# Expert-row input buffers of the MoE phase: ring depth, SBUF layout and load/transpose semaphore counts

A Trainium2 kernel in raw Bass, reviewed for correctness before it was run.

## The reference

~~~python
import numpy as np
import jax
import jax.numpy as jnp
def _softmax(x, axis=-1):
    return jax.nn.softmax(x, axis=axis)
def _gelu(x):
    return jax.nn.gelu(x, approximate=True)
def _silu(x):
    return jax.nn.silu(x)
def _sigmoid(x):
    return jax.nn.sigmoid(x)
def _layernorm(x, axis=-1, eps=1e-05):
    m = jnp.mean(x, axis=axis, keepdims=True)
    v = jnp.var(x, axis=axis, keepdims=True)
    return (x - m) / jnp.sqrt(v + eps)
def _scatter_add(tgt, idx, src, axis=0):
    return tgt.at[idx].add(src)
def _segment_sum(src, seg, n):
    return jax.ops.segment_sum(src, seg, n)
kernel_name = 'mk_sandwich_d1_jaxref_r4_2c6490'
def setup_inputs(seed: int=0):
    np.random.seed(seed)
    _w = jnp.asarray
    def _L0_attn_setup():
        import jax, jax.numpy as jnp
        import numpy as np
        H = 16
        KVH = 4
        D = 128
        HID = 512
        EPS = 1e-06
        GROUPS = H // KVH
        def elu_plus_one(x):
            return jax.nn.elu(x) + 1.0
        def _repeat_kv(x, b, s):
            x = x.reshape(b, s, KVH, 1, D)
            x = jnp.broadcast_to(x, (b, s, KVH, GROUPS, D))
            return x.reshape(b, s, H * D)
        def _split_heads(x, b, s, nh):
            return x.reshape(b, s, nh, D).transpose(0, 2, 1, 3)
        key = jax.random.key(seed)
        ks = jax.random.split(key, 8)
        s = 0.02
        return {'hidden_states': jax.random.normal(ks[0], (2, 1024, HID), jnp.float32), 'Wq': jax.random.normal(ks[1], (H * D, HID), jnp.float32) * s, 'bq': jnp.zeros((H * D,), jnp.float32), 'Wk': jax.random.normal(ks[2], (KVH * D, HID), jnp.float32) * s, 'bk': jnp.zeros((KVH * D,), jnp.float32), 'Wv': jax.random.normal(ks[3], (KVH * D, HID), jnp.float32) * s, 'bv': jnp.zeros((KVH * D,), jnp.float32), 'Wo': jax.random.normal(ks[4], (HID, H * D), jnp.float32) * s}
    _L0_attn_in = _L0_attn_setup()
    def _L0_ffn_setup():
        import jax, jax.numpy as jnp
        import numpy as np
        E = 32
        K = 8
        H = 512
        F = 192
        B, S = (1, 256)
        def _moe(x, wg, w1, v1, w2):
            T = x.shape[0]
            logits = x @ wg.T
            scores = jax.nn.softmax(logits, axis=-1)
            weights, idx = jax.lax.top_k(scores, K)
            weights = weights / jnp.sum(weights, axis=-1, keepdims=True)
            flat_e = idx.reshape(-1)
            flat_t = jnp.repeat(jnp.arange(T), K)
            flat_w = weights.reshape(-1)
            order = jnp.argsort(flat_e)
            e_s = flat_e[order]
            t_s = flat_t[order]
            w_s = flat_w[order]
            group_sizes = jnp.bincount(e_s, length=E).astype(jnp.int32)
            xs = x[t_s]
            g = jax.lax.ragged_dot(xs, w1, group_sizes)
            u = jax.lax.ragged_dot(xs, v1, group_sizes)
            h = jax.nn.silu(g) * u
            ys = jax.lax.ragged_dot(h, w2, group_sizes)
            out = jnp.zeros((T, x.shape[1]), x.dtype).at[t_s].add(ys * w_s[:, None])
            return out
        key = jax.random.key(seed)
        k0, k1, k2, k3, k4 = jax.random.split(key, 5)
        scale = 0.02
        return {'hidden_states': jax.random.normal(k0, (B, S, H), jnp.float32), 'wg': jax.random.normal(k1, (E, H), jnp.float32) * scale, 'w1': jax.random.normal(k2, (E, H, F), jnp.float32) * scale, 'v1': jax.random.normal(k3, (E, H, F), jnp.float32) * scale, 'w2': jax.random.normal(k4, (E, F, H), jnp.float32) * scale}
    _L0_ffn_in = _L0_ffn_setup()
    _d = {'L0_attn_hidden_states': _L0_attn_in['hidden_states'], 'L0_attn_Wq': _L0_attn_in['Wq'], 'L0_attn_bq': _L0_attn_in['bq'], 'L0_attn_Wk': _L0_attn_in['Wk'], 'L0_attn_bk': _L0_attn_in['bk'], 'L0_attn_Wv': _L0_attn_in['Wv'], 'L0_attn_bv': _L0_attn_in['bv'], 'L0_attn_Wo': _L0_attn_in['Wo'], 'L0_ffn_wg': _L0_ffn_in['wg'], 'L0_ffn_w1': _L0_ffn_in['w1'], 'L0_ffn_v1': _L0_ffn_in['v1'], 'L0_ffn_w2': _L0_ffn_in['w2']}
    _x0 = _d['L0_attn_hidden_states']
    _d['L0_attn_hidden_states'] = jax.random.normal(jax.random.fold_in(jax.random.key(seed), 1), (2, 2048, 512), dtype=_x0.dtype)
    del _x0
    return _d
def reference(L0_attn_hidden_states, L0_attn_Wq, L0_attn_bq, L0_attn_Wk, L0_attn_bk, L0_attn_Wv, L0_attn_bv, L0_attn_Wo, L0_ffn_wg, L0_ffn_w1, L0_ffn_v1, L0_ffn_w2):
    def _L0_attn_ref(hidden_states, Wq, bq, Wk, bk, Wv, bv, Wo):
        import jax, jax.numpy as jnp
        import numpy as np
        H = 16
        KVH = 4
        D = 128
        HID = 512
        EPS = 1e-06
        GROUPS = H // KVH
        def elu_plus_one(x):
            return jax.nn.elu(x) + 1.0
        def _repeat_kv(x, b, s):
            x = x.reshape(b, s, KVH, 1, D)
            x = jnp.broadcast_to(x, (b, s, KVH, GROUPS, D))
            return x.reshape(b, s, H * D)
        def _split_heads(x, b, s, nh):
            return x.reshape(b, s, nh, D).transpose(0, 2, 1, 3)
        b, s, _ = hidden_states.shape
        q = hidden_states @ Wq.T + bq
        k = hidden_states @ Wk.T + bk
        v = hidden_states @ Wv.T + bv
        k = _repeat_kv(k, b, s)
        v = _repeat_kv(v, b, s)
        q = _split_heads(q, b, s, H)
        k = _split_heads(k, b, s, H)
        v = _split_heads(v, b, s, H)
        sq = elu_plus_one(q)
        sk = elu_plus_one(k)
        kv = jnp.einsum('bhsd,bhse->bhde', sk, v)
        qkv = jnp.einsum('bhsd,bhde->bhse', sq, kv)
        k_sum = sk.sum(axis=2)
        norm = jnp.einsum('bhsd,bhd->bhs', sq, k_sum)
        attn = qkv / (norm[..., None] + EPS)
        attn = attn.transpose(0, 2, 1, 3).reshape(b, s, H * D)
        return attn @ Wo.T
    def _L0_ffn_ref(hidden_states, wg, w1, v1, w2):
        import jax, jax.numpy as jnp
        import numpy as np
        E = 32
        K = 8
        H = 512
        F = 192
        B, S = (1, 256)
        def _moe(x, wg, w1, v1, w2):
            T = x.shape[0]
            logits = x @ wg.T
            scores = jax.nn.softmax(logits, axis=-1)
            weights, idx = jax.lax.top_k(scores, K)
            weights = weights / jnp.sum(weights, axis=-1, keepdims=True)
            flat_e = idx.reshape(-1)
            flat_t = jnp.repeat(jnp.arange(T), K)
            flat_w = weights.reshape(-1)
            order = jnp.argsort(flat_e)
            e_s = flat_e[order]
            t_s = flat_t[order]
            w_s = flat_w[order]
            group_sizes = jnp.bincount(e_s, length=E).astype(jnp.int32)
            xs = x[t_s]
            g = jax.lax.ragged_dot(xs, w1, group_sizes)
            u = jax.lax.ragged_dot(xs, v1, group_sizes)
            h = jax.nn.silu(g) * u
            ys = jax.lax.ragged_dot(h, w2, group_sizes)
            out = jnp.zeros((T, x.shape[1]), x.dtype).at[t_s].add(ys * w_s[:, None])
            return out
        Bb, Ss, Hh = hidden_states.shape
        x = hidden_states.reshape(Bb * Ss, Hh)
        out = _moe(x, wg, w1, v1, w2)
        return out.reshape(Bb, Ss, Hh)
    x = L0_attn_hidden_states
    x = x + _layernorm(_L0_attn_ref(_layernorm(x, axis=-1), L0_attn_Wq, L0_attn_bq, L0_attn_Wk, L0_attn_bk, L0_attn_Wv, L0_attn_bv, L0_attn_Wo), axis=-1)
    x = x + _layernorm(_L0_ffn_ref(_layernorm(x, axis=-1), L0_ffn_wg, L0_ffn_w1, L0_ffn_v1, L0_ffn_w2), axis=-1)
    return x
_drawn_inputs = setup_inputs
def setup_inputs(seed=0):
    import zlib
    import numpy as np
    out = dict(_drawn_inputs(seed))
    spreads = {'L0_attn_bq': (0.0, 2.0), 'L0_attn_bk': (0.0, 2.0), 'L0_attn_bv': (0.0, 0.1)}
    factors = {'L0_attn_Wq': 9.963}
    for name, (base, spread) in spreads.items():
        noise = np.random.default_rng([zlib.crc32(name.encode()), seed]).standard_normal(out[name].shape)
        drawn = base * np.exp(spread * noise) if base else spread * noise
        out[name] = jnp.asarray(drawn.astype(out[name].dtype))
    for name, factor in factors.items():
        out[name] = (out[name] * factor).astype(out[name].dtype)
    return out
~~~

## The kernel before

This version passed the check below.

Parts that the change does not touch are left out, as marked.

~~~python
import concourse.bass as bass
from concourse import mybir
from contextlib import ExitStack
BATCH, SEQ, HID = 2, 2048, 512
HEADS, KV_HEADS, HEAD_DIM = 16, 4, 128
EXPERTS, TOP_K, FFN = 32, 8, 192
P = 128
TOKENS = BATCH * SEQ
TILES = TOKENS // P
BATCH_TILES = SEQ // P
KC = HID // P
GROUP = HEADS // KV_HEADS
CHUNKS = HEADS // GROUP
ATTN_EPS, NORM_EPS = 1e-6, 1e-5
W_COL, ID_COL, ROW = HID, HID + EXPERTS, HID + EXPERTS + 4
PAIR = 2 * P
SPARE = 2 * P
PAGE = 2 * P
TRASH = TOKENS
UP = 2 * FFN
W13 = KC * UP
W2H, W2X = W13, W13 + HID
RAW_N = W13 + 2 * HID
LOW = RAW_N
W2L = LOW + W13
WSET = LOW + W13 + HID
PIECE = HID
LOW_PIECES, PIECES = 4, 5
WSETS = 4
PAGES = TOKENS * TOP_K // P + EXPERTS
EXTRA = PAGES
MAX_TILES = PAGES + 2
RING = 4
FSTEPS = TOKENS // PAIR
AHEAD = 4
FRING = 8
XRING = 14
FOUT = 4
YSLOTS = 4
def layer(nc, x_in, wkv_in, bq_in, bkv_in, wq_in, wo_in, wg_in, w13_in, w2_in, out):
    f32, f32r, i32, u32 = mybir.dt.float32, mybir.dt.float32r, mybir.dt.int32, mybir.dt.uint32
    ALU, ACT, AX = mybir.AluOpType, mybir.ActivationFunctionType, mybir.AxisListType
    sorted_dram = nc.dram_tensor("sorted_rows", ((PAGES + 1) * PAGE, ROW), f32, kind="Internal").ap()
    pages_dram = nc.dram_tensor("page_list", (TILES, EXPERTS, 2), f32, kind="Internal").ap()
    acc_dram = nc.dram_tensor("moe_sum", (TOKENS + SPARE, HID), f32, kind="Internal").ap()
    x2_dram = nc.dram_tensor("after_attention", (TOKENS, HID), f32, kind="Internal").ap()
    ctx = ExitStack()
    with ctx:
        def sb(name, shape, dt=f32):
            return ctx.enter_context(nc.sbuf_tensor(name, shape, dt))
        def sem(name):
            return ctx.enter_context(nc.semaphore(name))
        def wait(eng, s, v):
            if not (isinstance(v, int) and v <= 0):
                eng.wait_ge(s, v)
        def stand(eng):
            eng.sem_inc(s_stood, 1)
        WB = sb("WB", [P, 2 * KC * HEADS * HEAD_DIM + 2 * HEADS * HID], f32r)
        NQ, NM = KC * HEADS * HEAD_DIM, HEADS * HID
# ... lines 60 to 64 left out
        wkv_lo = m_lo[:, 0:KC * 2 * HID]
        XHF, XLF, SHF, SLF = [sb(name, [P, 2 * HID], f32r) for name in ("XH", "XL", "SH", "SL")]
        XH, XL, SH, SL = [t[:, :].rearrange("p (i k n) -> p i k n", i=2, k=KC) for t in (XHF, XLF, SHF, SLF)]
        RAW = sb("RAW", [P, RAW_N])
        raw2 = [RAW[:, 1024 * i:1024 * (i + 1)] for i in range(2)]
        YF = sb("Y", [P, 3 * HID + KV_HEADS * (HEAD_DIM + 1)])
        X = YF[:, 0:2 * HID].rearrange("p (i n) -> p i n", i=2)
        XN = YF[:, 2 * HID:3 * HID]
        LATE = sb("LATE", [P, RAW_N])
        XRES = LATE[:, 0:2 * HID].rearrange("p (i n) -> p i n", i=2)
        row = LATE[:, 2 * HID:4 * HID].rearrange("p (i n) -> p i n", i=2)
        ksum1 = LATE[:, 4 * HID:5 * HID]
        BIG = sb("BIG", [P, 4112])
        bkv = BIG[:, 0:1024]
        zk = BIG[:, 1024:1536]
        ek = BIG[:, 1536:2048]
        sk = BIG[:, 2048:3072].rearrange("p (i n) -> p i n", i=2)
        vx = BIG[:, 3072:3072 + 2 * KV_HEADS * (HEAD_DIM + 2)].rearrange("p (i h n) -> p i h n", i=2, h=KV_HEADS)
        z = BIG[:, 0:1024].rearrange("p (i n) -> p i n", i=2)
        e = BIG[:, 1024:2048].rearrange("p (i n) -> p i n", i=2)
        sqn = BIG[:, 2048:3072].rearrange("p (i n) -> p i n", i=2)
        prod = BIG[:, 3072:3584]
        on = BIG[:, 3584:4096]
        XR, SG, HX, TAIL = 0, 2 * ROW, 2 * ROW + 2 * FFN, ROW - W_COL
        WR = HX + 4 * P
        xr = BIG[:, XR:SG].rearrange("p (i n) -> p i n", i=2)
        hx = BIG[:, HX:WR].rearrange("p (i n) -> p i n", i=2)
        PADROW = WR + RING * TAIL
        padrow = BIG[:, PADROW:PADROW + 2 * ROW].rearrange("p (b n) -> p b n", b=2)
        COMPARE, COMPARES = PADROW + 2 * ROW, 3
        same = [BIG[:, COMPARE + i * MAX_TILES:COMPARE + (i + 1) * MAX_TILES] for i in range(COMPARES)]
        yb = X
        bq = sb("bq", [P, HEADS * HEAD_DIM])
        srow = sb("srow", [P, 2, ROW])
        kvs0 = sb("kvs0", [P, KV_HEADS * (HEAD_DIM + 1)])
        kvs1 = YF[:, 3 * HID:3 * HID + KV_HEADS * (HEAD_DIM + 1)]
        kvs = [t[:, :].rearrange("p (h n) -> p h n", h=KV_HEADS) for t in (kvs0, kvs1)]
        kvt = kvs0[:, 0:HID].rearrange("p (h n) -> p h n", h=KV_HEADS)
        x2t = kvt
        ksumb = [RAW[:, 2048:2048 + HID], ksum1]
        ident = sb("ident", [P, P])
        ones = sb("ones", [P, P])
        upper = sb("upper", [P, P])
        zero = row[:, 0, :]
        wg = sb("wg", [P, KC, EXPERTS])
        iota_e = sb("iota_e", [P, EXPERTS])
# ... lines 111 to 127 left out
        oh = sb("oh", [P, TOP_K, EXPERTS])
        msk = sb("msk", [P, EXPERTS])
        wun = ex
        wsum = sb("wsum", [P, 1])
        wrec = sb("wrec", [P, 1])
        rank = sb("rank", [P, EXPERTS])
        posf = sb("posf", [P, TOP_K])
        pos = sb("pos", [P, 2, TOP_K], u32)
        AT, ES = MAX_TILES + 2 + AHEAD, 4 * EXPERTS
        tn = bq[:, 0:ES].rearrange("p (i n) -> p i n", i=4)
        step = bq[:, ES:ES + 2 * EXPERTS].rearrange("p (i n) -> p i n", i=2)
        high_mark, low_mark = wg[:, 0, :], wg[:, 1, :]
        sign, keep = BIG[:, 4104:4106], BIG[:, 4106:4108]
        table = bq[0:1, 2 * ES:2 * ES + 4 * EXPERTS].bitcast(i32).rearrange("p (i n) -> p i n", i=4)
        words = bq[0:1, 7 * ES - EXPERTS:7 * ES]
        pair_n = bq[0:1, 3 * ES:3 * ES + 1].bitcast(i32)
        listed = bq[:, 3 * ES + 2:3 * ES + 2 + 2 * TILES // 4].rearrange("p (k j) -> p k j", j=2)
        at_listed = bq[:, 3 * ES + 32:3 * ES + 32 + TILES // 4]
        fours = bq[:, 3 * ES + 64:3 * ES + 64 + EXPERTS]
        iota_g = bq[:, 4 * ES:4 * ES + MAX_TILES]
        at_tile = bq[0:1, 7 * ES:7 * ES + 3 * AT].bitcast(i32).rearrange("p (i n) -> p i n", i=3)
        ti = ix8[:, 0:2].bitcast(i32)
        page0 = sb("page0", [P, EXPERTS])
        used = sb("used", [P, EXPERTS])
        need = sb("need", [P, EXPERTS])
# ... lines 153 to 157 left out
        odd = sb("odd", [P, 4])
        aidx = sb("aidx", [P, YSLOTS], i32)
        fa, fx = [WB[:, at:at + n * 2 * HID].bitcast(f32).rearrange("p (r j n) -> p r j n", r=n, j=2)
                  for at, n in ((0, FRING), (WSETS * WSET, XRING))]
        fn = BIG[:, 0:4096].rearrange("p (r j n) -> p r j n", r=FOUT, j=2)
        n = FRING * 2
        fbs = XRES[:, 0, 0:6 * n].rearrange("p (r j n) -> p r j n", r=FRING, j=2)
# ... lines 165 to 168 left out
        PS = ctx.enter_context(nc.psum_tensor("bank", [P, 8 * HID], f32))
        bank = [PS[:, i * HID:(i + 1) * HID] for i in range(8)]
        pt, pk, pv, pkv, pr = bank[0], bank[1:3], bank[3:5], bank[5:7], bank[7]
        pq, pst, po = bank[1:3], bank[3:5], bank[5:7]
        et, eu, eh, ed = bank[0:2], bank[2:4], bank[4:6], bank[6:8]
        ET, EU, EH, ED = 0, 2 * HID, 4 * HID, 6 * HID
        raws = [RAW, LATE]
# ... lines 176 to 193 left out
        s_x2, s_2bs, s_2mv, s_2ve, s_2rs, s_row = (sem("x2"), sem("x2_stats"), sem("x2_meanvar"), sem("x2_var_eps"),
                                                   sem("x2_rstd"), sem("row"))
        s_rt, s_x2t, s_lgt, s_lg, s_mx, s_nmx, s_ix, s_ixf = (sem("x2_transposed"), sem("x2t"), sem("logits"), sem("lg"),
                                                              sem("mx8"), sem("negmax"), sem("ix8"), sem("ixf"))
# ... lines 198 to 213 left out
        s_signs = sem("signs_ready")
        s_wr, s_T, s_exh, s_exl = sem("row_tails"), sem("e_transposed"), sem("e_high"), sem("e_low")
        s_U, s_sg, s_h = sem("e_up"), sem("e_silu"), sem("e_act")
        s_H, s_hh, s_hl = sem("e_act_transposed"), sem("e_act_high"), sem("e_act_low")
# ... lines 218 to 224 left out
        def pairs_of(lo, hi, eng, body):
            with eng.Fori(lo // 2, hi // 2) as p:
                body(2 * p, 0)
                body(2 * p + 1, 1)
        A_PLAN = [(0, 2), (2, 16), (16, 18), (18, 32)]
        B_PLAN = [(0, 6), (6, 16), (16, 20), (20, 30), (30, 36)]
        def run_a(eng, body):
            for lo, hi in A_PLAN:
                if hi - lo > 6:
                    pairs_of(lo, hi, eng, body)
                else:
                    for u in range(lo, hi):
                        body(u, u % 2)
        def run_b(eng, body):
            for lo, hi in B_PLAN:
                if hi - lo > 7:
                    pairs_of(lo, hi, eng, lambda t, s, b=lo // BATCH_TILES: body(t, s, b))
                else:
                    for t in range(lo, hi):
                        body(t, t % 2, min(t // BATCH_TILES, 1))
        def live(t, lag=0):
            return not isinstance(t, int) or 0 <= t - lag < TILES
        def each_expert(eng, row, body, rounds=((0, EXPERTS // WSETS - 1),)):
            eng.wait_ge(s_tabd, 1)
            def one(e, q, lo):
                word = eng.value_load(table[0:1, row, bass.ds(e, 1)], min_val=512 + 32768, max_val=8 * 32768 - 1)
                first, n, m = word & 511, (word >> 9) & 63, word >> 15
                body(e, q, first, n, m, lo)
                return first + n
            for lo, hi in rounds:
                with eng.Fori(lo, hi) as r:
                    for q in range(WSETS):
                        one(r * WSETS + q, q, lo)
            for e in range(WSETS * rounds[-1][1], EXPERTS):
                total = one(e, e % WSETS, rounds[-1][1])
            return total
        def at(base, parity, size, n):
            return bass.ds(parity * size + base, n)
        def load_weights(eng, e, i):
            to = raws[i]
            for part, src in ((to[:, 0:W13], w13_in[bass.ds(e, 1), :, :]), (to[:, W13:W13 + HID], w2_in[bass.ds(e, 1), 0:P, :]),
                              (to[0:64, W13 + HID:RAW_N], w2_in[bass.ds(e, 1), P:FFN, :]),
                              (to[64:P, W13 + HID:RAW_N], w2_in[bass.ds(e, 1), P:FFN, :])):
                eng.dma_start(part, src.rearrange("a p n -> p (a n)")).then_inc(s_ewr[i], 16)
        def converts(e):
            return not isinstance(e, int) or e + 2 < EXPERTS
        def moe_sp(sp):
            def fill_pads(e, done):
                row = sp.value_load(table[0:1, 2, bass.ds(e, 1)], min_val=0, max_val=PAGES * PAGE)
                sp.dma_start(sorted_dram[bass.ds(row, P), :], padrow[:, 0, :]).then_inc(done, 16)
            def load_rows(g):
                s = g & 1
                row = sp.value_load(at_tile[0:1, 2, bass.ds(g + 2, 1)], min_val=0, max_val=PAGES * PAGE)
                sp.wait_ge(s_T, g + 1)
                stand(sp)
                sp.wait_ge(s_wr, g + 1)
                stand(sp)
                wait(sp, s_ld, 16 * g)
                stand(sp)
                sp.dma_start(BIG[:, at(XR, s, ROW, ROW)], sorted_dram[bass.ds(row, P), :]).then_inc(s_ld, 16)
            def load_x2(f, r):
                sp.dma_start(fx[:, bass.ds(r, 1), :, :].rearrange("p a j n -> p (a j) n"),
                             x2_dram[bass.ds(f * PAIR, PAIR), :].rearrange("(j p) n -> p j n", p=P)).then_inc(s_fx, 16)
            sp.wait_ge(s_m, BATCH * HEADS)
            load_weights(sp, 0, 0)
            for i in range(2):
                sp.wait_ge(s_x2st[i], 16 * (TILES // 2))
            sp.wait_ge(s_rt, TILES)
            sp.wait_ge(s_srow, TILES)
            sp.wait_ge(s_rec, 4 * TILES)
            load_weights(sp, 1, 1)
            sp.wait_ge(s_pad0, 5)
            sp.dma_start(sorted_dram[EXTRA * PAGE:EXTRA * PAGE + P, :], padrow[:, 1, :]).then_inc(s_fillx, 16)
            sp.wait_ge(s_pst, 16 * TILES)
            for q in range(4):
# ... lines 300 to 313 left out
            for i in range(2):
                sp.sem_inc(s_fill[i], 16)
            def body(e, q, first, n, m, lo):
                i = q % 2
                if not isinstance(e, int) or e + AHEAD < EXPERTS:
                    sp.wait_ge(s_fill[i], (e - i) * 8 + 16)
                    stand(sp)
                if not isinstance(e, int) or e + AHEAD + 2 < EXPERTS:
                    fill_pads(e + AHEAD + 2, s_fill[i])
                if not isinstance(e, int) or e + 3 < EXPERTS:
                    sp.wait_ge(s_elo, e + 2)
                    stand(sp)
                    load_weights(sp, e + 3, (q + 1) % 2)
                if lo == 0:
                    load_x2(e, e)
                elif isinstance(e, int) and e - WSETS * lo < XRING - 12:
                    load_x2(e - WSETS * lo + 12, e - WSETS * lo + 12)
                with sp.Fori(0, n) as k:
                    load_rows(nc.s_assert_within(first + k + AHEAD, AHEAD, MAX_TILES + AHEAD - 1))
            total = each_expert(sp, 0, body, ((0, 3), (3, 6)))
            sp.wait_ge(s_ld, 16 * total + 16 * AHEAD)
            stand(sp)
            pairs = sp.value_load(pair_n[0:1, 0:1], min_val=TOKENS * TOP_K // P // 2, max_val=PAGES // 2)
            for i in range(2):
                sp.wait_ge(s_add[i], 16 * pairs + 16)
                stand(sp)
            def load(f, r):
# ... lines 341 to 343 left out
                sp.dma_start(out[bass.ds(f * PAIR, PAIR), :].rearrange("(j p) n -> p j n", p=P), fn[:, r, :, :]).then_inc(s_fst[r], 16)
            for f in range(FRING):
                load(f, f)
            for f in range(FSTEPS):
                store(f, f % FOUT)
                if f + FRING < FSTEPS:
                    load(f + FRING, f)
                if f + XRING < FSTEPS:
                    load_x2(f + XRING, f)
            for r in range(FOUT):
                sp.wait_ge(s_fst[r], 16 * (FSTEPS // FOUT))
        def moe_pe(pe):
            pe.sem_inc(s_T, 2)
            pe.sem_inc(s_U, 1)
            pe.sem_inc(s_H, 1)
            pe.sem_inc(s_D, 1)
            steps = TILES // 4
            pe.wait_ge(s_pld, 64)
            for k in range(steps + 1):
                pe.wait_ge(s_pcmp, k + 1)
                pages_of = listed[:, k, 1:2] if k < steps else col[:, 3:4]
                nc.tensor.matmul(bank[5][0:1, 0:MAX_TILES], pages_of, same[k % COMPARES], start=k == 0, stop=k == steps).then_inc(s_pmm, 1)
            pe.wait_ge(s_cmp, 1)
            for i in range(2):
                last = nc.tensor.matmul(bank[6 + i][0:1, 0:MAX_TILES], col[:, i:i + 1], iota_g[:, :], start=True, stop=True)
            last.then_inc(s_tmm, 1)
            def rows_t(g, s):
                pe.wait_ge(s_ld, 16 * g + 16)
                pe.wait_ge(s_exl, g)
                for k in range(KC):
                    last = nc.tensor.transpose(et[s][:, k * P:(k + 1) * P], xr[:, s, k * P:(k + 1) * P], ident[:, :])
                last.then_inc(s_T, 1)
            def up(g, s, e, off):
                pe.wait_ge(s_elo, e + 1)
                stand(pe)
                pe.wait_ge(s_exl, g + 2)
                pe.wait_ge(s_h, g + 1)
                for k in range(KC):
                    wh = WB[:, bass.ds(off + k * UP, UP)]
                    wl = WB[:, bass.ds(off + (LOW + k * UP), UP)]
                    nc.tensor.matmul(eu[s][:, 0:UP], XL[:, s, k, :], wh, start=k == 0, stop=False)
                    nc.tensor.matmul(eu[s][:, 0:UP], XH[:, s, k, :], wh, start=False, stop=False)
                    last = nc.tensor.matmul(eu[s][:, 0:UP], XH[:, s, k, :], wl, start=False, stop=k == KC - 1)
                last.then_inc(s_U, 1)
            def act_t(g, s):
                pe.wait_ge(s_h, g + 3)
                pe.wait_ge(s_hl, g + 2)
                for c in range(2):
                    last = nc.tensor.transpose(eh[s][:, c * P:(c + 1) * P], hx[:, s, c * P:(c + 1) * P], ident[:, :])
                last.then_inc(s_H, 1)
            def down(g, s, off):
                pe.wait_ge(s_hl, g + 4)
                pe.wait_ge(s_y, g + 3)
                w2h, w2l, w2x = [WB[:, bass.ds(off + o, HID)] for o in (W2H, W2L, W2X)]
                nc.tensor.matmul(ed[s], SL[:, s, 0, :], w2h, start=True, stop=False)
                nc.tensor.matmul(ed[s], SH[:, s, 0, :], w2h, start=False, stop=False)
                nc.tensor.matmul(ed[s], SH[:, s, 0, :], w2l, start=False, stop=False)
                nc.tensor.matmul(ed[s], SL[:, s, 1, :], w2x, start=False, stop=False)
                nc.tensor.matmul(ed[s], SH[:, s, 1, :], w2x, start=False, stop=True).then_inc(s_D, 1)
            def experts_at(i):
                word = pe.value_load(at_tile[0:1, 0, bass.ds(i, 1)], min_val=0, max_val=64 * EXPERTS - 1)
                now, before = word & (EXPERTS - 1), word >> 6
                return now, (now & (WSETS - 1)) * WSET, (before & (WSETS - 1)) * WSET
            pe.wait_ge(s_ld, 16)
            for k in range(KC):
                last = nc.tensor.transpose(et[0][:, k * P:(k + 1) * P], xr[:, 0, k * P:(k + 1) * P], ident[:, :])
            last.then_inc(s_T, 1)
            pe.wait_ge(s_tiles, 1)
            pairs = pe.value_load(pair_n[0:1, 0:1], min_val=TOKENS * TOP_K // P // 2, max_val=PAGES // 2)
            with pe.Fori(0, pairs) as p:
                for s in range(2):
                    g = 2 * p + s
                    e, now, before = experts_at(g)
                    rows_t(g + 1, 1 - s)
                    up(g, s, e, now)
                    act_t(g - 1, 1 - s)
                    down(g - 2, s, before)
            total = 2 * pairs
            rows_t(total + 1, 1)
            act_t(total - 1, 1)
            down(total - 2, 0, experts_at(total)[2])
            down(total - 1, 1, experts_at(total + 1)[2])
        def moe_act(act):
            act.sem_inc(s_y, 2)
            def weights_high(q, i, at_piece, scale=1.0):
                return nc.scalar.activation(WB[:, bass.ds(at_piece + q * WSET, PIECE)], raws[i][:, bass.ds(at_piece, PIECE)], ACT.Copy,
                                            scale=scale)
            def all_high(e):
                nc.scalar.activation(high_mark[:, bass.ds(e, 1)], mhalf[:, :], ACT.Copy).then_inc(s_ehx, 1)
            def rows_high(g, parity):
                act.wait_ge(s_T, g + 3)
                act.wait_ge(s_U, g)
                nc.scalar.activation(XHF[:, at(0, parity, HID, HID)], PS[:, at(ET, parity, HID, HID)], ACT.Copy).then_inc(s_exh, 1)
            def silu(g, parity):
                act.wait_ge(s_U, g + 2)
                act.wait_ge(s_h, g + 1)
                nc.scalar.activation(BIG[:, at(SG, parity, FFN, FFN)], PS[:, at(EU, parity, HID, FFN)], ACT.Silu).then_inc(s_sg, 1)
            def act_high(g, parity):
                act.wait_ge(s_H, g + 3)
                act.wait_ge(s_D, g + 2)
                nc.scalar.activation(SHF[:, at(0, parity, HID, 2 * P)], PS[:, at(EH, parity, HID, 2 * P)], ACT.Copy).then_inc(s_hh, 1)
            def evacuate(g, parity):
                act.wait_ge(s_D, g + 4)
                act.wait_ge(s_yf, g + 3)
                nc.scalar.activation(YF[:, bass.ds(((g + YSLOTS) & (YSLOTS - 1)) * HID, HID)], PS[:, at(ED, parity, HID, HID)], ACT.Copy).then_inc(s_y, 1)
            act.wait_ge(s_ex, TILES)
            nc.scalar.activation(negmax[:, :], mhalf[:, :], ACT.Silu)
            act.wait_ge(s_q, 4 * TILES)
            act.wait_ge(s_signs, 4)
            act.wait_ge(s_lgt, TILES)
            for e in range(2):
                act.wait_ge(s_ewr[e], 64)
                for piece in range(PIECES):
                    weights_high(e, e, piece * PIECE, sign[:, piece >> 2:(piece >> 2) + 1]).then_inc(s_eh, 1)
                all_high(e)
            act.wait_ge(s_T, 3)
            nc.scalar.activation(XHF[:, 0:HID], PS[:, ET:ET + HID], ACT.Copy).then_inc(s_exh, 1)
            act.wait_ge(s_T, 4)
            nc.scalar.activation(XHF[:, HID:2 * HID], PS[:, ET + HID:ET + 2 * HID], ACT.Copy).then_inc(s_exh, 1)
            def body(e, q, first, n, m, lo):
                to, i = (q + 2) % WSETS, q % 2
                def tile(g, k):
                    same = g & 1
                    other = (g + 1) & 1
                    silu(g, same)
                    act_high(g - 1, other)
                    evacuate(g - 2, same)
                    rows_high(g + 2, same)
                    if converts(e):
                        act.wait_ge(s_ewr[i], (e - i) * 32 + 128)
                        weights_high(to, i, (k & (LOW_PIECES - 1)) * PIECE).then_inc(s_eh, 1)
                with act.Fori(0, n) as k:
                    tile(first + k, k)
                if converts(e):
                    with act.Fori(m, PIECES) as k:
                        weights_high(to, i, k * PIECE, sign[:, bass.ds(k >> 2, 1)])
                    all_high(e + 2)
            total = each_expert(act, 0, body)
            act_high(total - 1, 1)
            evacuate(total - 2, 0)
            evacuate(total - 1, 1)
            for p in range(FSTEPS // FRING):
                for r in range(FRING):
# ... lines 487 to 495 left out
        def moe_dve(dve):
# ... lines 497 to 502 left out
            def low_or_both(q, i, k):
                last = k >> 2
                at_high = k * PIECE + q * WSET
                return nc.vector.scalar_tensor_tensor(WB[:, bass.ds(k * PIECE + (q * WSET + LOW) - last * LOW, PIECE)],
                                                      raws[i][:, bass.ds(k * PIECE, PIECE)], keep[:, bass.ds(last, 1)],
                                                      WB[:, bass.ds(at_high, PIECE)].bitcast(f32), ALU.mult, ALU.subtract)
            def all_low(e):
# ... lines 510 to 544 left out
            settled()
            done(nc.vector.scalar_tensor_tensor(odd[:, 1:2], odd[:, 0:1], float(YSLOTS), total, ALU.mult, ALU.subtract))
            done(nc.vector.tensor_copy(step[:, 1, 1:EXPERTS], tn[:, 2, 0:EXPERTS - 1]))
            done(nc.vector.memset(step[:, 1, 0:1], 0.0))
            done(nc.vector.memset(step[:, 0, :], 1.0))
            settled()
            done(nc.vector.tensor_tensor(tn[:, 3, :], tn[:, 3, :], tn[:, 2, :], ALU.subtract))
            done(nc.vector.tensor_scalar(odd[:, 2:3], odd[:, 0:1], float(YSLOTS // 2), None, ALU.mult))
            settled()
            done(nc.vector.memset(step[:, 0, 0:1], 0.0))
# ... lines 555 to 560 left out
            nc.vector.tensor_copy(pair_n[:, :], odd[0:1, 2:3]).then_inc(s_tabd, 1)
            for i, (which, src) in enumerate(((ident[:, 0:EXPERTS], step[:, 0, :]), (ident[:, 0:EXPERTS], step[:, 1, :]), (fours, tn[:, 3, :]),
                                              (ident[:, 0:EXPERTS], iota_e[:, :]))):
                done(nc.vector.tensor_tensor_reduce(oh[:, i, :], which, src, 1.0, 0.0, ALU.mult, ALU.add, col[:, i:i + 1]))
            settled()
# ... lines 566 to 570 left out
            for k in range(steps):
                if k >= COMPARES:
                    dve.wait_ge(s_pmm, k - COMPARES + 1)
                nc.vector.tensor_scalar(same[k % COMPARES], iota_g[:, :], at_listed[:, k:k + 1], None, ALU.is_equal).then_inc(s_pcmp, 1)
            for i in range(1, YSLOTS):
                spare = slice(i * EXPERTS, i * EXPERTS + 1)
                done(nc.vector.tensor_scalar(col[spare, 2:3], odd[spare, 3:4], float(i - 1), None, ALU.add))
                done(nc.vector.memset(col[spare, 3:4], float(EXTRA)))
                if i == 1:
                    done(nc.vector.tensor_tensor(col[spare, 1:2], odd[spare, 3:4], tn[spare, 3, EXPERTS - 1:EXPERTS], ALU.subtract))
                else:
                    done(nc.vector.memset(col[spare, 1:2], 1.0))
            settled()
# ... lines 584 to 594 left out
            nc.vector.scalar_tensor_tensor(at_tile[:, 0, 2:MAX_TILES], iota_g[0:1, 0:MAX_TILES - 2], 64.0, iota_g[0:1, 2:MAX_TILES], ALU.mult, ALU.add)
            nc.vector.tensor_scalar(at_tile[:, 0, MAX_TILES:MAX_TILES + 2], iota_g[0:1, MAX_TILES - 2:MAX_TILES], 64.0, None, ALU.mult)
            dve.wait_ge(s_pmm, steps + 1)
            nc.vector.tensor_scalar(at_tile[:, 2, 2:2 + MAX_TILES], bank[5][0:1, 0:MAX_TILES], float(PAGE), None, ALU.mult).then_inc(s_tiles, 1)
            dve.wait_ge(s_o, 4 * TILES)
            nc.vector.memset(SH[:, 0, 0:2, :].bitcast(f32), 0.0)
            nc.vector.memset(SL[:, 0, 0:2, :].bitcast(f32), 0.0)
            done(nc.vector.memset(hx[:, 1, :], 0.0))
            settled()
            dve.sem_inc(s_exl, 1)
            dve.sem_inc(s_h, 2)
            dve.sem_inc(s_hl, 2)
            dve.sem_inc(s_wr, 2)
            dve.sem_inc(s_aid, 1)
            def tail_at(g):
                return ((g + RING) & (RING - 1)) * TAIL
            def rows_low(g, parity):
                dve.wait_ge(s_T, g + 3)
                dve.wait_ge(s_aid, g)
                nc.vector.tensor_copy(BIG[:, bass.ds(tail_at(g) + WR, TAIL)], BIG[:, at(XR + W_COL, parity, ROW, TAIL)]).then_inc(s_wr, 1)
                dve.wait_ge(s_exh, g + 1)
                nc.vector.tensor_tensor(XLF[:, at(0, parity, HID, HID)], PS[:, at(ET, parity, HID, HID)],
                                        XHF[:, at(0, parity, HID, HID)].bitcast(f32), ALU.subtract).then_inc(s_exl, 1)
            def gate(g, parity, e):
                dve.wait_ge(s_sg, g + 1)
                dve.wait_ge(s_H, g + 1)
                dve.wait_ge(s_wr, g + 3)
                w = BIG[:, bass.ds(tail_at(g) + e + WR, 1)]
                nc.vector.scalar_tensor_tensor(BIG[:, at(HX, parity, 2 * P, P)], BIG[:, at(SG, parity, FFN, P)], w,
                                               PS[:, at(EU + FFN, parity, HID, P)], ALU.mult, ALU.mult)
                shape, twice = (P, 2, FFN - P), "p (a n) -> p a n"
                nc.vector.scalar_tensor_tensor(BIG[:, at(HX + P, parity, 2 * P, P)].rearrange(twice, a=2),
                                               BIG[:, at(SG + P, parity, FFN, FFN - P)].rearrange(twice, a=1).to_broadcast(shape), w,
                                               PS[:, at(EU + FFN + P, parity, HID, FFN - P)].rearrange(twice, a=1).to_broadcast(shape),
                                               ALU.mult, ALU.mult).then_inc(s_h, 1)
            def act_low(g, parity):
                dve.wait_ge(s_hh, g + 2)
                nc.vector.tensor_tensor(SLF[:, at(0, parity, HID, 2 * P)], PS[:, at(EH, parity, HID, 2 * P)],
                                        SHF[:, at(0, parity, HID, 2 * P)].bitcast(f32), ALU.subtract).then_inc(s_hl, 1)
            def add_index(g, parity):
                dve.wait_ge(s_yf, g + 3)
                nc.vector.tensor_copy(aidx[:, bass.ds((g + YSLOTS) & (YSLOTS - 1), 1)], BIG[:, bass.ds(tail_at(g) + (WR + ID_COL - W_COL), 1)]).then_inc(s_aid, 1)
            first_low(1)
            for i in range(2):
                dve.wait_ge(s_T, 3 + i)
                nc.vector.tensor_copy(BIG[:, WR + i * TAIL:WR + (i + 1) * TAIL], BIG[:, XR + i * ROW + W_COL:XR + (i + 1) * ROW]).then_inc(s_wr, 1)
                dve.wait_ge(s_exh, 1 + i)
                half = slice(i * HID, (i + 1) * HID)
                nc.vector.tensor_tensor(XLF[:, half], PS[:, ET + i * HID:ET + (i + 1) * HID], XHF[:, half].bitcast(f32),
                                        ALU.subtract).then_inc(s_exl, 1)
            def body(e, q, first, n, m, lo):
                to, i = (q + 2) % WSETS, q % 2
                def tile(g, k):
                    same = g & 1
                    other = (g + 1) & 1
                    gate(g, same, e)
                    act_low(g - 1, other)
                    add_index(g - 2, same)
                    rows_low(g + 2, same)
                    if converts(e):
                        dve.wait_ge(s_eh, g + (2 * PIECES + 1))
                        weights_low(to, i, (k & (LOW_PIECES - 1)) * PIECE)
                with dve.Fori(0, n) as k:
                    tile(first + k, k)
                if converts(e):
                    dve.wait_ge(s_ehx, e + 3)
                    stand(dve)
                    with dve.Fori(m, PIECES) as k:
                        low_or_both(to, i, k)
                    all_low(e + 2)
            total = each_expert(dve, 0, body)
            act_low(total - 1, 1)
            add_index(total - 2, 0)
            add_index(total - 1, 1)
            def stats(f, r):
                dve.wait_ge(s_fl[r], (f - r) * (16 // FRING) + 16)
# ... lines 671 to 695 left out
        def moe_pool(pool, add_rows):
            pool.sem_inc(s_yf, 5)
            pool.wait_ge(s_tiles, 1)
            pairs = pool.value_load(pair_n[0:1, 0:1], min_val=TOKENS * TOP_K // P // 2, max_val=PAGES // 2)
            with pool.Fori(0, pairs >> 1) as p:
                for s in range(YSLOTS):
# ... lines 702 to 800 left out
        def _(pe):
# ... lines 802 to 854 left out
            for b in range(BATCH):
                pe.wait_ge(s_diag, KV_HEADS * (b + 1))
                wait(pe, s_ksum, b)
                nc.tensor.matmul(pr[:, :], ones[:, :], prod, start=True, stop=True).then_inc(s_ksb, 1)
            pe.wait_ge(s_wlo, KC + 16)
            pe.wait_ge(s_wg, 32)
# ... lines 861 to 932 left out
        def _(act):
# ... lines 934 to 988 left out
            def b_body(t, s, b):
                fixed = isinstance(t, int)
                for c in range(CHUNKS):
# ... lines 992 to 1022 left out
                    if c == 3 and live(t, 3):
                        wait(act, s_sc[1 - s], (t - 3 - (1 - s)) * 64)
                        nc.scalar.activation(srow[:, 1 - s, 0:HID], row[:, 1 - s, :], ACT.Copy).then_inc(s_srow, 1)
                    if c == 3 and live(t, 1):
                        act.wait_ge(s_ors, t)
# ... lines 1028 to 1042 left out
        def _(dve):
# ... lines 1044 to 1155 left out
            def place(t, s):
# ... lines 1157 to 1178 left out
                wait(dve, s_sc[s], (t - s) * 64)
                nc.vector.tensor_scalar(srow[:, s, W_COL:W_COL + EXPERTS], wun[:, :], wrec[:, 0:1], None, ALU.mult).then_inc(s_wd, 1)
                dve.wait_ge(s_spot, 3 * t + 3)
                nc.vector.tensor_tensor(oh[:, :, :], oh[:, :, :],
# ... lines 1183 to 1191 left out
            def list_places(t, s):
                wait(dve, s_id, 2 * t)
                nc.vector.tensor_copy(srow[:, s, ID_COL:ID_COL + 1], idf[:, :]).then_inc(s_id, 1)
                dve.wait_ge(s_id, 2 * t + 1)
                nc.vector.tensor_scalar(idf[:, :], idf[:, :], float(P), None, ALU.add).then_inc(s_id, 1)
# ... lines 1197 to 1240 left out
        def _(pool):
            nc.gpsimd.memset(ident[:, :], 0.0).then_inc(s_consts2, 1)
            nc.gpsimd.memset(upper[:, :], 1.0).then_inc(s_consts2, 1)
            pool.wait_ge(s_consts2, 2)
# ... lines 1245 to 1306 left out
            def b_body(t, s, b):
                fixed = isinstance(t, int)
                for c in range(CHUNKS):
# ... lines 1310 to 1323 left out
                    if c == 0 and fixed and t == TILES + 1:
                        nc.gpsimd.memset(sign, 1.0).then_inc(s_signs, 1)
                        nc.gpsimd.memset(keep, 1.0).then_inc(s_signs, 1)
                        pool.wait_ge(s_signs, 2)
                        nc.gpsimd.memset(sign[0:64, 1:2], -1.0).then_inc(s_signs, 1)
                        nc.gpsimd.memset(keep[0:64, 1:2], 0.0).then_inc(s_signs, 1)
                        pool.wait_ge(s_st, 4 * TILES)
                        nc.gpsimd.memset(BIG[:, WR:PADROW + 2 * ROW], 0.0).then_inc(s_pad0, 1)
                        pool.wait_ge(s_pad0, 3)
                        nc.gpsimd.iota(padrow[:, :, HID + EXPERTS:ROW], [[P, 2], [0, ROW - ID_COL]], base=TRASH, channel_multiplier=1,
# ... lines 1334 to 1340 left out
def kernel(**inputs):
# ... lines 1342 to 1360 left out
    args = [nc.dram_tensor(k, v.shape, mybir.dt.from_np(v.dtype), kind="ExternalInput").ap() for k, v in arrays.items()]
    out = nc.dram_tensor("out", (TOKENS, HID), mybir.dt.float32, kind="ExternalOutput").ap()
# ... lines 1363 to 1367 left out
~~~

## The change

The change gives the gathered expert rows four SBUF slots instead of two, so that SP can keep row loads further ahead of the PE transposes and have two loads in flight. Space comes from moving `srow` into `BIG`, where the finished scatter buffers become row slots 2 and 3; the other MoE regions of `BIG`, apart from `sign` and `keep`, are repacked below the ring. Loads are counted in pairs on `s_ld`, and the PE loop is unrolled by four so that each slot index is static. The credits and offsets of `s_T` and `s_wr` move from 2 to `RSLOTS`.

~~~diff
--- before.py
+++ after.py
@@ -35,9 +35,9 @@
 AHEAD = 4
 FRING = 8
 XRING = 14
 FOUT = 4
-YSLOTS = 4
+YSLOTS, RSLOTS = 4, 4
 def layer(nc, x_in, wkv_in, bq_in, bkv_in, wq_in, wo_in, wg_in, w13_in, w2_in, out):
     f32, f32r, i32, u32 = mybir.dt.float32, mybir.dt.float32r, mybir.dt.int32, mybir.dt.uint32
     ALU, ACT, AX = mybir.AluOpType, mybir.ActivationFunctionType, mybir.AxisListType
     sorted_dram = nc.dram_tensor("sorted_rows", ((PAGES + 1) * PAGE, ROW), f32, kind="Internal").ap()
@@ -73,9 +73,9 @@
         LATE = sb("LATE", [P, RAW_N])
         XRES = LATE[:, 0:2 * HID].rearrange("p (i n) -> p i n", i=2)
         row = LATE[:, 2 * HID:4 * HID].rearrange("p (i n) -> p i n", i=2)
         ksum1 = LATE[:, 4 * HID:5 * HID]
-        BIG = sb("BIG", [P, 4112])
+        BIG = sb("BIG", [P, 4112 + 2 * ROW + 4])
         bkv = BIG[:, 0:1024]
         zk = BIG[:, 1024:1536]
         ek = BIG[:, 1536:2048]
         sk = BIG[:, 2048:3072].rearrange("p (i n) -> p i n", i=2)
@@ -84,19 +84,20 @@
         e = BIG[:, 1024:2048].rearrange("p (i n) -> p i n", i=2)
         sqn = BIG[:, 2048:3072].rearrange("p (i n) -> p i n", i=2)
         prod = BIG[:, 3072:3584]
         on = BIG[:, 3584:4096]
-        XR, SG, HX, TAIL = 0, 2 * ROW, 2 * ROW + 2 * FFN, ROW - W_COL
+        SG, HX, TAIL = 0, 2 * FFN, ROW - W_COL
         WR = HX + 4 * P
-        xr = BIG[:, XR:SG].rearrange("p (i n) -> p i n", i=2)
+        XR = 4112 + 2 * ROW - RSLOTS * ROW
+        xr = BIG[:, XR:XR + RSLOTS * ROW].rearrange("p (i n) -> p i n", i=RSLOTS)
         hx = BIG[:, HX:WR].rearrange("p (i n) -> p i n", i=2)
         PADROW = WR + RING * TAIL
         padrow = BIG[:, PADROW:PADROW + 2 * ROW].rearrange("p (b n) -> p b n", b=2)
         COMPARE, COMPARES = PADROW + 2 * ROW, 3
         same = [BIG[:, COMPARE + i * MAX_TILES:COMPARE + (i + 1) * MAX_TILES] for i in range(COMPARES)]
         yb = X
         bq = sb("bq", [P, HEADS * HEAD_DIM])
-        srow = sb("srow", [P, 2, ROW])
+        srow = BIG[:, 4112:4112 + 2 * ROW].rearrange("p (i n) -> p i n", i=2)
         kvs0 = sb("kvs0", [P, KV_HEADS * (HEAD_DIM + 1)])
         kvs1 = YF[:, 3 * HID:3 * HID + KV_HEADS * (HEAD_DIM + 1)]
         kvs = [t[:, :].rearrange("p (h n) -> p h n", h=KV_HEADS) for t in (kvs0, kvs1)]
         kvt = kvs0[:, 0:HID].rearrange("p (h n) -> p h n", h=KV_HEADS)
@@ -136,9 +137,9 @@
         AT, ES = MAX_TILES + 2 + AHEAD, 4 * EXPERTS
         tn = bq[:, 0:ES].rearrange("p (i n) -> p i n", i=4)
         step = bq[:, ES:ES + 2 * EXPERTS].rearrange("p (i n) -> p i n", i=2)
         high_mark, low_mark = wg[:, 0, :], wg[:, 1, :]
-        sign, keep = BIG[:, 4104:4106], BIG[:, 4106:4108]
+        sign, keep = BIG[:, 4112 + 2 * ROW:4112 + 2 * ROW + 2], BIG[:, 4112 + 2 * ROW + 2:4112 + 2 * ROW + 4]
         table = bq[0:1, 2 * ES:2 * ES + 4 * EXPERTS].bitcast(i32).rearrange("p (i n) -> p i n", i=4)
         words = bq[0:1, 7 * ES - EXPERTS:7 * ES]
         pair_n = bq[0:1, 3 * ES:3 * ES + 1].bitcast(i32)
         listed = bq[:, 3 * ES + 2:3 * ES + 2 + 2 * TILES // 4].rearrange("p (k j) -> p k j", j=2)
@@ -272,17 +273,16 @@
             def fill_pads(e, done):
                 row = sp.value_load(table[0:1, 2, bass.ds(e, 1)], min_val=0, max_val=PAGES * PAGE)
                 sp.dma_start(sorted_dram[bass.ds(row, P), :], padrow[:, 0, :]).then_inc(done, 16)
             def load_rows(g):
-                s = g & 1
                 row = sp.value_load(at_tile[0:1, 2, bass.ds(g + 2, 1)], min_val=0, max_val=PAGES * PAGE)
                 sp.wait_ge(s_T, g + 1)
                 stand(sp)
                 sp.wait_ge(s_wr, g + 1)
                 stand(sp)
-                wait(sp, s_ld, 16 * g)
+                wait(sp, s_ld, g // 2 * 32 if isinstance(g, int) else (g >> 1) * 32)
                 stand(sp)
-                sp.dma_start(BIG[:, at(XR, s, ROW, ROW)], sorted_dram[bass.ds(row, P), :]).then_inc(s_ld, 16)
+                sp.dma_start(BIG[:, at(XR, g & (RSLOTS - 1), ROW, ROW)], sorted_dram[bass.ds(row, P), :]).then_inc(s_ld, 16)
             def load_x2(f, r):
                 sp.dma_start(fx[:, bass.ds(r, 1), :, :].rearrange("p a j n -> p (a j) n"),
                              x2_dram[bass.ds(f * PAIR, PAIR), :].rearrange("(j p) n -> p j n", p=P)).then_inc(s_fx, 16)
             sp.wait_ge(s_m, BATCH * HEADS)
@@ -352,9 +352,9 @@
                     load_x2(f + XRING, f)
             for r in range(FOUT):
                 sp.wait_ge(s_fst[r], 16 * (FSTEPS // FOUT))
         def moe_pe(pe):
-            pe.sem_inc(s_T, 2)
+            pe.sem_inc(s_T, RSLOTS)
             pe.sem_inc(s_U, 1)
             pe.sem_inc(s_H, 1)
             pe.sem_inc(s_D, 1)
             steps = TILES // 4
@@ -366,13 +366,14 @@
             pe.wait_ge(s_cmp, 1)
             for i in range(2):
                 last = nc.tensor.matmul(bank[6 + i][0:1, 0:MAX_TILES], col[:, i:i + 1], iota_g[:, :], start=True, stop=True)
             last.then_inc(s_tmm, 1)
-            def rows_t(g, s):
-                pe.wait_ge(s_ld, 16 * g + 16)
+            def rows_t(g, i, p):
+                s = i % 2
+                pe.wait_ge(s_ld, 64 * p + (32 + 32 * (i // 2)))
                 pe.wait_ge(s_exl, g)
                 for k in range(KC):
-                    last = nc.tensor.transpose(et[s][:, k * P:(k + 1) * P], xr[:, s, k * P:(k + 1) * P], ident[:, :])
+                    last = nc.tensor.transpose(et[s][:, k * P:(k + 1) * P], xr[:, i, k * P:(k + 1) * P], ident[:, :])
                 last.then_inc(s_T, 1)
             def up(g, s, e, off):
                 pe.wait_ge(s_elo, e + 1)
                 stand(pe)
@@ -403,24 +404,24 @@
             def experts_at(i):
                 word = pe.value_load(at_tile[0:1, 0, bass.ds(i, 1)], min_val=0, max_val=64 * EXPERTS - 1)
                 now, before = word & (EXPERTS - 1), word >> 6
                 return now, (now & (WSETS - 1)) * WSET, (before & (WSETS - 1)) * WSET
-            pe.wait_ge(s_ld, 16)
+            pe.wait_ge(s_ld, 32)
             for k in range(KC):
                 last = nc.tensor.transpose(et[0][:, k * P:(k + 1) * P], xr[:, 0, k * P:(k + 1) * P], ident[:, :])
             last.then_inc(s_T, 1)
             pe.wait_ge(s_tiles, 1)
             pairs = pe.value_load(pair_n[0:1, 0:1], min_val=TOKENS * TOP_K // P // 2, max_val=PAGES // 2)
-            with pe.Fori(0, pairs) as p:
-                for s in range(2):
-                    g = 2 * p + s
+            with pe.Fori(0, pairs >> 1) as p:
+                for i in range(RSLOTS):
+                    g, s = RSLOTS * p + i, i % 2
                     e, now, before = experts_at(g)
-                    rows_t(g + 1, 1 - s)
+                    rows_t(g + 1, (i + 1) % RSLOTS, p + (i + 1) // RSLOTS)
                     up(g, s, e, now)
                     act_t(g - 1, 1 - s)
                     down(g - 2, s, before)
             total = 2 * pairs
-            rows_t(total + 1, 1)
+            rows_t(total + 1, 1, pairs >> 1)
             act_t(total - 1, 1)
             down(total - 2, 0, experts_at(total)[2])
             down(total - 1, 1, experts_at(total + 1)[2])
         def moe_act(act):
@@ -430,9 +431,9 @@
                                             scale=scale)
             def all_high(e):
                 nc.scalar.activation(high_mark[:, bass.ds(e, 1)], mhalf[:, :], ACT.Copy).then_inc(s_ehx, 1)
             def rows_high(g, parity):
-                act.wait_ge(s_T, g + 3)
+                act.wait_ge(s_T, g + RSLOTS + 1)
                 act.wait_ge(s_U, g)
                 nc.scalar.activation(XHF[:, at(0, parity, HID, HID)], PS[:, at(ET, parity, HID, HID)], ACT.Copy).then_inc(s_exh, 1)
             def silu(g, parity):
                 act.wait_ge(s_U, g + 2)
@@ -455,11 +456,11 @@
                 act.wait_ge(s_ewr[e], 64)
                 for piece in range(PIECES):
                     weights_high(e, e, piece * PIECE, sign[:, piece >> 2:(piece >> 2) + 1]).then_inc(s_eh, 1)
                 all_high(e)
-            act.wait_ge(s_T, 3)
+            act.wait_ge(s_T, RSLOTS + 1)
             nc.scalar.activation(XHF[:, 0:HID], PS[:, ET:ET + HID], ACT.Copy).then_inc(s_exh, 1)
-            act.wait_ge(s_T, 4)
+            act.wait_ge(s_T, RSLOTS + 2)
             nc.scalar.activation(XHF[:, HID:2 * HID], PS[:, ET + HID:ET + 2 * HID], ACT.Copy).then_inc(s_exh, 1)
             def body(e, q, first, n, m, lo):
                 to, i = (q + 2) % WSETS, q % 2
                 def tile(g, k):
@@ -603,23 +604,23 @@
             settled()
             dve.sem_inc(s_exl, 1)
             dve.sem_inc(s_h, 2)
             dve.sem_inc(s_hl, 2)
-            dve.sem_inc(s_wr, 2)
+            dve.sem_inc(s_wr, RSLOTS)
             dve.sem_inc(s_aid, 1)
             def tail_at(g):
                 return ((g + RING) & (RING - 1)) * TAIL
             def rows_low(g, parity):
-                dve.wait_ge(s_T, g + 3)
+                dve.wait_ge(s_T, g + RSLOTS + 1)
                 dve.wait_ge(s_aid, g)
-                nc.vector.tensor_copy(BIG[:, bass.ds(tail_at(g) + WR, TAIL)], BIG[:, at(XR + W_COL, parity, ROW, TAIL)]).then_inc(s_wr, 1)
+                nc.vector.tensor_copy(BIG[:, bass.ds(tail_at(g) + WR, TAIL)], BIG[:, at(XR + W_COL, (g + RSLOTS) & (RSLOTS - 1), ROW, TAIL)]).then_inc(s_wr, 1)
                 dve.wait_ge(s_exh, g + 1)
                 nc.vector.tensor_tensor(XLF[:, at(0, parity, HID, HID)], PS[:, at(ET, parity, HID, HID)],
                                         XHF[:, at(0, parity, HID, HID)].bitcast(f32), ALU.subtract).then_inc(s_exl, 1)
             def gate(g, parity, e):
                 dve.wait_ge(s_sg, g + 1)
                 dve.wait_ge(s_H, g + 1)
-                dve.wait_ge(s_wr, g + 3)
+                dve.wait_ge(s_wr, g + RSLOTS + 1)
                 w = BIG[:, bass.ds(tail_at(g) + e + WR, 1)]
                 nc.vector.scalar_tensor_tensor(BIG[:, at(HX, parity, 2 * P, P)], BIG[:, at(SG, parity, FFN, P)], w,
                                                PS[:, at(EU + FFN, parity, HID, P)], ALU.mult, ALU.mult)
                 shape, twice = (P, 2, FFN - P), "p (a n) -> p a n"
@@ -635,9 +636,9 @@
                 dve.wait_ge(s_yf, g + 3)
                 nc.vector.tensor_copy(aidx[:, bass.ds((g + YSLOTS) & (YSLOTS - 1), 1)], BIG[:, bass.ds(tail_at(g) + (WR + ID_COL - W_COL), 1)]).then_inc(s_aid, 1)
             first_low(1)
             for i in range(2):
-                dve.wait_ge(s_T, 3 + i)
+                dve.wait_ge(s_T, RSLOTS + 1 + i)
                 nc.vector.tensor_copy(BIG[:, WR + i * TAIL:WR + (i + 1) * TAIL], BIG[:, XR + i * ROW + W_COL:XR + (i + 1) * ROW]).then_inc(s_wr, 1)
                 dve.wait_ge(s_exh, 1 + i)
                 half = slice(i * HID, (i + 1) * HID)
                 nc.vector.tensor_tensor(XLF[:, half], PS[:, ET + i * HID:ET + (i + 1) * HID], XHF[:, half].bitcast(f32),
~~~

## The check

The check is the build for the chip, then a run in the instruction-level simulator with its race detector on. The run must end, and the outputs must be finite and agree with the reference within bounds. The ways it can end:

A. it passes
B. a data race: two accesses to the same memory (SBUF, PSUM or DRAM) that nothing orders, a PSUM bank conflict among them
C. a semaphore race: a wait that different increments can meet, or an increment or clear that is not ordered with a wait and can change what the wait sees
D. deadlock or hang: instructions wait on each other for ever, whether the build finds the cycle, the simulator stops, or the run times out
E. NaN or inf turns up in an output or on the way
F. wrong values: finite, but they differ from the reference by more than the check allows
G. a read of memory that was never written or still holds another tile's data, or an access out of bounds
H. the build refuses the kernel: no space, an operand or instruction that the hardware rules do not allow, or a check of the builder such as low-precision accumulation
I. the chip stops the program with an error

## The review, before the run

**Layout of `BIG`, in floats.** ROW is 548.
- MoE layout: SG 0–384, hx 384–896, tail ring 896–1040, padrow 1040–2136, `same` 2136–3006 (MAX_TILES is 290).
- `xr` starts at 4112+1096−2192 = 3016 and ends at 5208. `sign` and `keep` take 5208–5212, the end of the tensor.
- No two of these regions overlap. Slots 2 and 3 are exactly `srow` (4112–5208). The earlier views `vx` (ends 4112) and `on` (ends 4096) stay clear of `srow`.

**New aliases with the attention phase.**
- Slots 0 and 1 now cover `prod`, `on` and the tail of `sqn`. The first load waits for `s_wr`, whose credit comes from DVE after `dve.wait_ge(s_o, 4 * TILES)`. The loaded rows also come from the scatters, whose data depends on `on` and `sqn` through x2, `row` and `srow`.
- Slots 2 and 3 need every scatter to have finished reading `srow`. SP must already await those scatters before reading `sorted_dram`. The lines are not shown, but that DRAM dependency existed before the change.
- The pool memset now covers `z` from 896 and nearly all of `e`. It follows `pool.wait_ge(s_st, 4 * TILES)`; `sqn` should be the last product of `z` and `e`, so finished transposes imply finished reads. This rests partly on unseen lines.
- `same` now lies over `sqn`. DVE writes it after routing the last tile, which follows the transposes of `sqn` in PE order.

**Slot reuse.** Load g waits for `s_T` ≥ g+1 and `s_wr` ≥ g+1, each with four initial credits. Load 4 therefore needs five of each, so tile 0 is transposed and its tail copied. In general load g+4 follows both readers of slot g&3.

**`s_ld`.** Loads g and g+1 may be in flight together. SP waits for 32·(g//2) before either, so every earlier pair is complete. PE waits for `64 * p + (32 + 32 * (i // 2))`, which is 32·(g//2+1): both loads in full. No visible wait uses a count between pairs, so partial DMA increments cannot satisfy one. The initial wait of 32 and SP's last wait of 16·total+64 fit total+4 loads.

**Loop counts.** `pairs` is YSLOTS//2 times an integer, hence even, and `pairs >> 1` loses nothing. PE transposes tile 0, then 1 to total, then total+1. The last call uses slot 1 and p = pairs>>1, which is right because total is a multiple of four. At i=3 the call uses slot 0 and p+1, also right.

**Shifted waits.** ACT and DVE use `g + RSLOTS + 1` for `s_T`; `gate` uses the same for `s_wr`; the prologue uses `RSLOTS + 1` and `RSLOTS + 2`. All name the same tile as before.

**Deadlock.** For even g, `rows_t(g)` now also needs load g+1, issued in SP's trip for tile g−3. That load needs tile g−3 transposed and its tail copied. Entering that expert needs DVE through at most tile g−4, so transposes up to g−2. PE has done all of these when it reaches `rows_t(g)`, so there is no cycle.

**Final phase.** `fn` covers slots 0 and 1 only up to 4096. SP drains `s_ld` and `s_add` before loading `fa`, which ACT's `fn` writes consume. The last PE row read precedes the final `down`, so it is ordered too.

**Indices, space, numerics.** The dynamic slice reaches at most 3·548+3016+548 = 5208. The removed `srow` offsets the growth of `BIG` except for four floats per partition. SBUF is tight, so a small allocation risk remains. Arithmetic and PSUM banks are unchanged, and slots are fully loaded before reads.

**Least trusted place:** the moved regions against the attention phase, above all the pool memset over `z` and `e`, since some ordering lines are hidden.

Chances: A 82%, B 6%, C 2%, D 3%, E 1%, F 1%, G 1%, H 4%, I 0%.

Forecast: A.

## The result

The version passed the check. It also gave the right result on a Trainium2 chip.

## Which parts matter

Each of these was run through the same check:

- the change without its part at lines 434 to 607 (from `act.wait_ge(s_T, g + 3)`) of the kernel before: failed with a data race ("PsumBankConflict: PSUM bank conflict (core 0): PE WRITE(bank) and the earlier Activation READ(bank) both use PSUM bank 0, partitions 0-31, and nothing orders them: the earlier instruction is Activation instruction #1320 and engine PE is only synchronized with Activation instructions through #1313. Two engines may not access one 2048-byte PSUM bank within the same 32-partition quadrant at the same time, reads included and whether or not their bytes overlap (here partitions 0-127 on Activation and 0-127 on PE): the bank is one single-ported RAM per partiti")
- the change without its part at lines 612 to 639 (from `dve.wait_ge(s_T, g + 3)`) of the kernel before: failed with a data race ("RaceCondition: Single-core race (core 0) / READ(BIG) without proper synchronization with prior op WRITE(BIG) that updates rows_loaded to 16, but this READ only waited on rows_loaded >= 0. The prior op is SDMA packets on HWDGE queue of SP (qSPDynamicHW) engines 0,1,2,3,4,5,6,7,8,9,10,11,12,13,14,15 (#256 on engine 0). / Prior Instruction I-648 :  SP DMACopy out=[dt.float32@BIG_set+3016:[[5212, 128], [1, 548]], R64[SP_bcreg0_lo:SP_bcreg0_hi]] in=[dt.float32@sorted_rows_set:R[SP_tmp_646][[548, 128], [1, 548]], R64[SP_bcreg0_lo:SP_bcreg0_hi]] queue=qSPDynami")

## Why

The riskiest part is the set of shifted counts. `pe.sem_inc(s_T, RSLOTS)` puts four credits on `s_T` before any transpose, so a consumer of tile g must wait for g + 5. Each reader was moved to match: `act.wait_ge(s_T, g + RSLOTS + 1)`, the same line on DVE, and the prologue waits of `RSLOTS + 1` and `RSLOTS + 2`.

Two runs with a part left out show that the readers' shifts carry weight.

- **Without the ACT part.** This part also holds the `s_wr` credit. The old `act.wait_ge(s_T, 3)` and `act.wait_ge(s_T, 4)` are then met by the four credits alone. The run failed with a bank conflict on PSUM bank 0, PE write against an earlier Activation read. Bank 0 is `et[0]`, which the first transposes fill and the first XHF copy reads.
- **Without the later DVE part.** `dve.wait_ge(s_T, 3 + i)` is likewise met by credit. The tool reports a read of `BIG` that "only waited on rows_loaded >= 0" against a DMA written at `BIG_set+3016`. Since XR = 4112 + 1096 − 2192 = 3016, that is row slot 0. The read fits DVE's first tail copy, though the part of the message printed does not name the reading engine.

With the shift in place, DVE's wait for 5 needs the transpose of tile 0. PE made that transpose after `pe.wait_ge(s_ld, 32)`, so the load is ordered before the copy.

**Slot reuse.** Load g waits for `s_T` and `s_wr` of at least g + 1, each with four credits. Load 4 needs five of each: tile 0 transposed and its tail copied. Both readers of slot 0 are then done. A credit larger than the ring would let a load overwrite an unread slot; not run.

**Shared load semaphore.** Loads g and g + 1, g even, may be in flight together. SP waits for `(g >> 1) * 32` before either, so all earlier pairs have landed. PE waits for `64 * p + (32 + 32 * (i // 2))`, which for tile 4p + i is the end of its own pair. Keeping `16 * g + 16` for an even tile would let increments from two loads meet the wait together. The Trainium skill, "DMA: Bandwidth & Descriptors", describes that failure for two DMAs sharing one semaphore. This slip was not run here.

**Unroll by four.** `pairs` comes from `float(YSLOTS // 2)` times `odd[:, 0:1]`, whose computation is left out. If that is a whole number, `pairs` is even and `pairs >> 1` drops nothing; the pool loop already ran `pairs >> 1` trips of `YSLOTS` tiles before the change. The call at i = 3 moves to slot 0 with p + 1. The last call, for tile total + 1, uses slot 1 and `pairs >> 1`, because total is a multiple of four.

**Layout.** SG, hx, tails, padrow and `same` end at 3006. The ring takes 3016 to 5208, and `sign` and `keep` end at 5212, the row pitch that the tool prints. Slots 2 and 3 lie exactly where `srow` now is.

**Not settled.** The order between the attention phase's use of `BIG` and its new MoE tenants rests on the clean pass and on lines partly left out. No run removes the layout, the pair counting or the unroll alone. The omitted ACT part also held the `s_wr` credit, and the omitted DVE part also held the tail copy's slot index and the wait of `gate` on `s_wr`, so none of these was tested by itself.

## On a chip

A right result on a Trainium2 chip is reported, so the simulator's pass is backed by a run. Nothing shown says how many seeds or runs that was, and a chip run need not meet every order in which DMA completions can arrive. The order of row loads therefore rests on the counts in the code.

## The review in hindsight

The forecast was right. The deciding steps were "All name the same tile as before" for the shifted waits and the pair arithmetic for `s_ld`. The two runs with parts left out bear on the first: with the old constants the initial credits meet the waits, and races follow. The review's chance of 6% for a data race, its largest for any failure, pointed at the kind that both of those runs showed.

One small flaw is real. The review says the pool memset covers "nearly all of `e`". The memset runs from 896 to 2136, while `e` is 1024 to 2048, so it covers all of `e` and the first 88 floats of `sqn`. The conclusion does not change, since the wait on `s_st` was already the guard it relied on. That guard's meaning depends on lines left out, and the review said so.

It named the moved regions as the least trusted place. The runs with parts left out do not test the order of those regions against the attention phase, so they neither support nor weaken that ranking; only the pass bears on it.

## What to carry to other kernels

When a ring deepens by raising a semaphore's initial credit, move every consumer's wait on that semaphore by the same amount, prologue waits included. The producer's wait for a free slot, here `sp.wait_ge(s_T, g + 1)`, is the one the credit feeds, and it stays. A consumer's wait left at the old number can be met before the work it names is done, in the prologue by the credit alone: here that gave a PSUM bank conflict in one run and an unordered read of a DMA's destination in the other. When two DMAs in flight share one semaphore, wait only for counts at which both have landed in full, and check that no later DMA on that semaphore can start before then, as SP's wait on `s_ld` ensures here, since the skill's DMA page says an intermediate value does not tell which bytes are there.
